# A change to a kernel

A Trainium2 kernel in Tile for eight cores. Each change is traced through the code before it is run; then its result is given, and at the end why.

## The inputs

From the reference program:

~~~python
kernel_name = 'mk_recurrent_d1_jaxref_r4_894da2'
_drawn_inputs = setup_float32
def setup_float32(seed: int=0):
    np.random.seed(seed)
    _w = jnp.asarray
    def _L0_attn_setup():
        import jax, jax.numpy as jnp
        import numpy as np
        HIDDEN = 512
        KEY = 512
        EPS = 1e-05
        key = jax.random.key(0)
        k1, k2, k3 = jax.random.split(key, 3)
        B, S = (4, 512)
        x = jax.random.normal(k1, (B, S, HIDDEN), dtype=jnp.float32)
        bq = 1.0 / np.sqrt(HIDDEN)
        qkv = jax.random.uniform(k2, (HIDDEN, KEY * 3), minval=-bq, maxval=bq, dtype=jnp.float32)
        bo = 1.0 / np.sqrt(KEY)
        o_proj = jax.random.uniform(k3, (KEY, HIDDEN), minval=-bo, maxval=bo, dtype=jnp.float32)
        gamma = jnp.ones((HIDDEN,), dtype=jnp.float32)
        beta = jnp.zeros((HIDDEN,), dtype=jnp.float32)
        return {'x': x, 'qkv': qkv, 'o_proj': o_proj, 'gamma': gamma, 'beta': beta}
    _L0_attn_in = _L0_attn_setup()
    def _L0_ffn_setup():
        import jax, jax.numpy as jnp
        import numpy as np
        from jax import lax
        E = 8
        K = 2
        D = 512
        H = 352
        NS = 2
        B, T = (2, 512)
        EPS = 1e-20
        HS = H * NS
        def _silu(v):
            return v * jax.nn.sigmoid(v)
        key = jax.random.key(0)
        ks = jax.random.split(key, 8)
        s = 0.02
        return {'x': jax.random.normal(ks[0], (B, T, D), jnp.float32), 'router_w': jax.random.normal(ks[1], (E, D), jnp.float32) * 0.006, 'wg': jax.random.normal(ks[2], (E, D, H), jnp.float32) * s, 'wu': jax.random.normal(ks[3], (E, D, H), jnp.float32) * s, 'wd': jax.random.normal(ks[4], (E, H, D), jnp.float32) * s, 'sg': jax.random.normal(ks[5], (D, HS), jnp.float32) * s, 'su': jax.random.normal(ks[6], (D, HS), jnp.float32) * s, 'sd': jax.random.normal(ks[7], (HS, D), jnp.float32) * s}
    _L0_ffn_in = _L0_ffn_setup()
    _d = {'L0_attn_x': _L0_attn_in['x'], 'L0_attn_qkv': _L0_attn_in['qkv'], 'L0_attn_o_proj': _L0_attn_in['o_proj'], 'L0_attn_gamma': _L0_attn_in['gamma'], 'L0_attn_beta': _L0_attn_in['beta'], 'L0_ffn_router_w': _L0_ffn_in['router_w'], 'L0_ffn_wg': _L0_ffn_in['wg'], 'L0_ffn_wu': _L0_ffn_in['wu'], 'L0_ffn_wd': _L0_ffn_in['wd'], 'L0_ffn_sg': _L0_ffn_in['sg'], 'L0_ffn_su': _L0_ffn_in['su'], 'L0_ffn_sd': _L0_ffn_in['sd']}
    _x0 = _d['L0_attn_x']
    _d['L0_attn_x'] = jax.random.normal(jax.random.fold_in(jax.random.key(0), 1), (4, 1024, 512), dtype=_x0.dtype)
    del _x0
    return _d
def setup_float32(seed=0):
    import zlib
    import numpy as np
    out = dict(_drawn_inputs(seed))
    spreads = {'L0_attn_gamma': (1.0, 0.6), 'L0_attn_beta': (0.0, 0.8)}
    factors = {'L0_attn_qkv': 8.0,
     'L0_attn_o_proj': 8.0,
     'L0_ffn_router_w': 4.543,
     'L0_ffn_wg': 3.986,
     'L0_ffn_wu': 3.902,
     'L0_ffn_wd': 3.905}
    for name, (base, spread) in spreads.items():
        noise = np.random.default_rng([zlib.crc32(name.encode()), seed]).standard_normal(out[name].shape)
        drawn = base * np.exp(spread * noise) if base else spread * noise
        out[name] = jnp.asarray(drawn.astype(out[name].dtype))
    for name, factor in factors.items():
        out[name] = (out[name] * factor).astype(out[name].dtype)
    return out
def setup_inputs():
    return {k: jnp.asarray(v).astype(jnp.bfloat16) for k, v in setup_float32(0).items()}
~~~

## The kernel

This version passes the check below.

~~~python
import numpy as np
import concourse.bass as bass
import concourse.tile as tile
from concourse import mybir
from concourse.libnrt import (
    PhysicalAddress,
    get_dma_mask_from_physical,
    logical_to_physical_core_id,
)
from concourse.masks import make_identity
BF = mybir.dt.bfloat16
FH = mybir.dt.float16
F32 = mybir.dt.float32
ALU = mybir.AluOpType
ACT = mybir.ActivationFunctionType
PSUM = bass.MemoryType.PSUM
P = 128
D = 512
KT = 4
E = 8
H = 352
HS = 704
NJ = 4
EPS = 1e-5
NEG = -1e30
SCALE = 1.0 / float(np.sqrt(512.0))
HT = [(0, 128), (128, 128), (256, 96)]
C = 176
NS = C * E
NT = NS // 128
BIG = 65536.0
DX = D + E
ST = [(i * 128, min(128, HS - i * 128)) for i in range(6)]
def input_shard_spec():
    return {"L0_attn_x": (("core_a", "core_b"), None, None)}
def kernel(tc, ins, outs):
    nc = tc.nc
    x = ins["L0_attn_x"]
    qkv = ins["L0_attn_qkv"]
    out = outs[0]
    pid = nc.sync.partition_id()
    half = nc.sync.snap(pid % 2)
    half2 = nc.sync.snap(1 - half)
    hsel_tab = nc.inline_tensor(
        np.stack([np.full((P, 1), NEG, np.float32), np.zeros((P, 1), np.float32)])
    )
    xd = nc.dram_tensor("xd_slots", [NS, DX], FH)
    yd = nc.dram_tensor("yd_slots", [NS, D], BF)
    with (
        tc.sbuf_pool(name="const", bufs=1) as cp,
        tc.sbuf_pool(name="work", bufs=2) as wp,
        tc.tile_pool(name="ps1", bufs=8, space=PSUM) as ps1,
    ):
        xv = x[0].rearrange("(j h p) d -> h p j d", j=NJ, h=2, p=P)
        x_own = [cp.tile([P, D], BF, name=f"x_own{j}") for j in range(NJ)]
        x_oth = cp.tile([P, NJ, D], BF, name="x_oth")
        for j in range(NJ):
            nc.sync.dma_start(out=x_own[j][:], in_=xv[bass.ds(half, 1), :, j, :].rearrange("o p d -> (o p) d"))
        rw_sb = cp.tile([E, D], BF, name="rw_sb")
        nc.scalar.dma_start(out=rw_sb[:], in_=ins["L0_ffn_router_w"][:, :])
        zt = cp.tile([P, DX], FH, name="zt")
        nc.vector.memset(zt[:], 0.0)
        sg = cp.tile([P, KT, HS], BF, name="sg", tag="L0")
        su = cp.tile([P, KT, HS], BF, name="su", tag="L1")
        sd = cp.tile([P, 6, D], BF, name="sd", tag="L2")
        nc.sync.dma_start(out=sg[:], in_=ins["L0_ffn_sg"].rearrange("(k p) h -> p k h", p=P))
        nc.sync.dma_start(out=su[:], in_=ins["L0_ffn_su"].rearrange("(k p) h -> p k h", p=P))
        nc.sync.dma_start(out=x_oth[:], in_=xv[bass.ds(half2, 1)].rearrange("o p j d -> (o p) j d"))
        nc.sync.dma_start(out=sd[:, 0:5, :], in_=ins["L0_ffn_sd"][0:640, :].rearrange("(k p) h -> p k h", p=P))
        nc.sync.dma_start(out=sd[0:64, 5, :], in_=ins["L0_ffn_sd"][640:704, :])
        zero = nc.sync.dma_start(out=xd.ap().rearrange("(t p) d -> p t d", p=P),
                                 in_=zt[:].unsqueeze(1).broadcast_to([P, NT, DX]))
        hsel = cp.tile([P, 1], F32, name="hsel")
        nc.sync.dma_start(out=hsel[:], in_=hsel_tab[bass.ds(half, 1)].rearrange("o p c -> (o p) c"))
        gam = cp.tile([P, KT], BF, name="gam")
        bet = cp.tile([P, KT], BF, name="bet")
        with nc.allow_non_contiguous_dma(reason="tiny"):
            nc.sync.dma_start(out=gam[:], in_=ins["L0_attn_gamma"].rearrange("(k p) -> p k", p=P))
            nc.sync.dma_start(out=bet[:], in_=ins["L0_attn_beta"].rearrange("(k p) -> p k", p=P))
        wqkv = cp.tile([P, KT, 3 * D], BF, name="wqkv")
        nc.sync.dma_start(out=wqkv[:], in_=qkv.rearrange("(k p) h -> p k h", p=P))
        wg, wu, wd = [], [], []
        for e in range(E):
            g_ = cp.tile([P, KT, H], BF, name="wg_", tag="wg", bufs=3)
            u_ = cp.tile([P, KT, H], BF, name="wu_", tag="wu", bufs=3)
            d_ = cp.tile([P, 3, D], BF, name="wd_", tag="wd", bufs=3)
            wg.append(g_); wu.append(u_); wd.append(d_)
        def load_expert(e):
            nc.sync.dma_start(out=wg[e][:], in_=ins["L0_ffn_wg"][e].rearrange("(k p) h -> p k h", p=P))
            nc.sync.dma_start(out=wu[e][:], in_=ins["L0_ffn_wu"][e].rearrange("(k p) h -> p k h", p=P))
            nc.sync.dma_start(out=wd[e][:, 0:2, :], in_=ins["L0_ffn_wd"][e, 0:256, :].rearrange("(k p) h -> p k h", p=P))
            nc.sync.dma_start(out=wd[e][0:96, 2, :], in_=ins["L0_ffn_wd"][e, 256:352, :])
        for e in range(3):
            load_expert(e)
        idb = cp.tile([P, P], BF, name="idb")
        make_identity(nc, idb[:])
        idh = cp.tile([P, P], FH, name="idh")
        nc.vector.tensor_copy(idh[:], idb[:])
        mhalf = cp.tile([P, NJ], F32, name="mhalf")
        nc.gpsimd.memset(mhalf[:], -0.5)
        tri = cp.tile([P, P], BF, name="tri")
        nc.gpsimd.memset(tri[:], 1.0)
        nc.gpsimd.affine_select(
            out=tri[:], in_=tri[:], compare_op=ALU.is_gt, fill=0.0,
            base=0, pattern=[[1, P]], channel_multiplier=-1,
        )
        ones = cp.tile([P, P], BF, name="ones")
        nc.gpsimd.memset(ones[:], 1.0)
        ioe_i = cp.tile([P, E], mybir.dt.int32, name="ioe_i")
        nc.gpsimd.iota(ioe_i[:], pattern=[[1, E]], base=0, channel_multiplier=0)
        ioe = cp.tile([P, E], F32, name="ioe")
        ioc = cp.tile([P, E], F32, name="ioc")
        nc.vector.tensor_copy(ioe[:], ioe_i[:])
        nc.vector.tensor_scalar(out=ioc[:], in0=ioe[:], scalar1=float(C), scalar2=None, op0=ALU.mult)
        xs = cp.tile([P, NJ, DX], FH, name="xs")
        xn = xs[:, :, 0:D]
        gates = xs[:, :, D:]
        xh = cp.tile([P, 2 * NJ, D], FH, name="xh")
        def stats(xt, which):
            mv = cp.tile([P, NJ, 2], F32, name=f"mv{which}")
            ve = cp.tile([P, NJ, 2], F32, name=f"ve{which}")
            rr = cp.tile([P, NJ, 2], F32, name=f"rr{which}")
            nb = cp.tile([P, NJ], F32, name=f"nb{which}")
            for j in range(NJ):
                st = wp.tile([P, 6], F32, name="st", bufs=4)
                nc.vector.bn_stats(st[:], xt(j))
                nc.vector.bn_aggr(mv[:, j, :], st[:])
                nc.vector.tensor_scalar(out=ve[:, j, 0:1], in0=mv[:, j, 1:2], scalar1=EPS, scalar2=None, op0=ALU.add)
                nc.vector.tensor_scalar(out=ve[:, j, 1:2], in0=mv[:, j, 1:2], scalar1=1.0 + EPS, scalar2=EPS * EPS, op0=ALU.mult, op1=ALU.add)
                if which == 0:
                    nc.gpsimd.tensor_tensor(out=rr[:, j, :], in0=ve[:, j, :], in1=mhalf[:, 0:2], op=ALU.pow)
                    nc.vector.tensor_scalar(
                        out=xn[:, j, :], in0=xt(j), scalar1=mv[:, j, 0:1], scalar2=rr[:, j, 0:1],
                        op0=ALU.subtract, op1=ALU.mult)
            if which == 1:
                nc.gpsimd.tensor_tensor(out=rr[:, :, 1], in0=ve[:, :, 1], in1=mhalf[:], op=ALU.pow)
            return mv, rr, nb
        def second(xt, which, mv, rr, nb):
            nc.vector.scalar_tensor_tensor(out=nb[:], in0=mv[:, :, 0], scalar=-1.0, in1=rr[:, :, 1], op0=ALU.mult, op1=ALU.mult)
            for j in range(NJ):
                nc.scalar.activation(xh[:, 2 * j + which, :], xt(j), ACT.Identity, scale=rr[:, j, 1:2], bias=nb[:, j : j + 1])
        def transp(dst, src, ident, dt, eng):
            pt = ps1.tile([P, KT, P], dt, name="pt", tag="mm")
            for k in range(KT):
                nc.tensor.transpose(pt[:, k, :], src[:, k * P : (k + 1) * P], ident)
            if eng == "v":
                nc.vector.tensor_copy(dst, pt[:])
            else:
                nc.scalar.copy(dst, pt[:])
        rwT = cp.tile([P, KT, E], BF, name="rwT")
        pw = ps1.tile([P, KT, E], BF, name="pw", tag="mm")
        for k in range(KT):
            nc.tensor.transpose(pw[:, k, :], rw_sb[:, k * P : (k + 1) * P], idb[0:E, 0:E])
        nc.scalar.copy(rwT[:], pw[:])
        xrT = cp.tile([P, KT, NJ * P], BF, name="xrT", tag="a4")
        for j in range(NJ):
            transp(xrT[:, :, j * P : (j + 1) * P], x_own[j], idb[:], BF, "s")
        plg = ps1.tile([P, NJ + 1, E], F32, name="plg", tag="mm")
        for j in range(NJ):
            for k in range(KT):
                nc.tensor.matmul(plg[:, j, :], lhsT=xrT[:, k, j * P : (j + 1) * P], rhs=rwT[:, k, :],
                                 start=(k == 0), stop=(k == KT - 1))
        for k in range(KT):
            nc.tensor.matmul(plg[:, NJ, :], lhsT=ones[:], rhs=rwT[:, k, :], start=(k == 0), stop=(k == KT - 1))
        own = lambda j: x_own[j][:]
        mv0, rr0, nb0 = stats(own, 0)
        r10 = rr0[:, :, 0]
        xnT = cp.tile([P, KT, NJ * P], FH, name="xnT", tag="b4")
        for j in range(NJ):
            transp(xnT[:, :, j * P : (j + 1) * P], xn[:, j, :], idh[:], FH, "s")
        acc = cp.tile([P, NJ, D], BF, name="acc")
        hS = cp.tile([P, 6, NJ * P], BF, name="hS", tag="L3")
        def shared_up(i):
            o, n = ST[i]
            gu = [ps1.tile([P, D], F32, name="gu", tag="mm") for _ in range(2)]
            for s, w in ((0, sg), (1, su)):
                for k in range(KT):
                    nc.tensor.matmul(gu[s][0:n, :], lhsT=w[:, k, o : o + n], rhs=xnT[:, k, :],
                                     start=(k == 0), stop=(k == KT - 1))
            sl = wp.tile([P, D], BF, name="sl")
            nc.scalar.activation(sl[0:n, :], gu[0][0:n, :], ACT.Silu)
            nc.vector.tensor_tensor(out=hS[0:n, i, :], in0=sl[0:n, :], in1=gu[1][0:n, :], op=ALU.mult)
        shared_up(0)
        sumw = cp.tile([P, E], F32, name="sumw")
        nc.scalar.copy(sumw[:], plg[:, NJ, :])
        lg = cp.tile([P, NJ, E], F32, name="lg")
        lg2 = cp.tile([P, NJ, E], F32, name="lg2")
        nmr = cp.tile([P, NJ], F32, name="nmr")
        SH = [P, NJ, E]
        nc.vector.scalar_tensor_tensor(out=nmr[:], in0=mv0[:, :, 0], scalar=-1.0, in1=r10, op0=ALU.mult, op1=ALU.mult)
        nc.vector.tensor_tensor(out=lg[:], in0=plg[:, 0:NJ, :], in1=r10.unsqueeze(2).broadcast_to(SH), op=ALU.mult)
        nc.vector.tensor_tensor(out=lg2[:], in0=sumw[:].unsqueeze(1).broadcast_to(SH), in1=nmr[:].unsqueeze(2).broadcast_to(SH), op=ALU.mult)
        nc.vector.tensor_tensor(out=lg[:], in0=lg[:], in1=lg2[:], op=ALU.add)
        top = cp.tile([P, NJ, 8], F32, name="top")
        idx = cp.tile([P, NJ, 8], mybir.dt.uint32, name="idx")
        for j in range(NJ):
            nc.vector.max(top[:, j, :], lg[:, j, :])
        for j in range(NJ):
            nc.vector.max_index(idx[:, j, :], top[:, j, :], lg[:, j, :])
        idf = cp.tile([P, 2, NJ], F32, name="idf")
        nc.vector.tensor_copy(idf[:].rearrange("p s j -> p j s"), idx[:, :, 0:2])
        oh = cp.tile([P, 2, NJ, E], F32, name="oh")
        nc.vector.tensor_tensor(
            out=oh[:].rearrange("p s j e -> p (s j) e"),
            in0=idf[:].rearrange("p s j -> p (s j)").unsqueeze(2).broadcast_to([P, 2 * NJ, E]),
            in1=ioe[:].unsqueeze(1).broadcast_to([P, 2 * NJ, E]), op=ALU.is_equal)
        mm_ = cp.tile([P, NJ, E], BF, name="mm_")
        nc.vector.tensor_tensor(out=mm_[:], in0=oh[:, 0], in1=oh[:, 1], op=ALU.add)
        shared_up(1)
        prk = ps1.tile([P, NJ, E], F32, name="prk", tag="mm")
        nc.tensor.matmul(prk[:], lhsT=tri[:], rhs=mm_[:], start=True, stop=False)
        for j in range(NJ - 1):
            nc.tensor.matmul(prk[:, j + 1 :, :], lhsT=ones[:],
                             rhs=mm_[:, j : j + 1, :].broadcast_to([P, NJ - 1 - j, E]),
                             start=False, stop=(j == NJ - 2))
        ovf = cp.tile([P, NJ, E], F32, name="ovf")
        nc.vector.tensor_scalar(out=ovf[:], in0=prk[:], scalar1=float(C), scalar2=BIG, op0=ALU.is_ge, op1=ALU.mult)
        nc.vector.tensor_tensor(out=ovf[:], in0=ovf[:], in1=prk[:], op=ALU.add)
        nc.vector.tensor_tensor(out=ovf[:], in0=ovf[:], in1=ioc[:].unsqueeze(1).broadcast_to([P, NJ, E]), op=ALU.add)
        for s in range(2):
            nc.vector.tensor_tensor(out=oh[:, s], in0=oh[:, s], in1=ovf[:], op=ALU.mult)
        sf = cp.tile([P, 2, NJ], F32, name="sf")
        nc.vector.tensor_reduce(out=sf[:], in_=oh[:], axis=mybir.AxisListType.X, op=ALU.add)
        slot = cp.tile([P, 2, NJ], mybir.dt.int32, name="slot")
        nc.vector.tensor_copy(slot[:], sf[:])
        ssum = cp.tile([P, NJ], F32, name="ssum")
        ex = cp.tile([P, NJ, E], F32, name="ex")
        ev = cp.tile([P, NJ, E], F32, name="ev")
        den = cp.tile([P, NJ], F32, name="den")
        nc.vector.tensor_tensor(out=ev[:], in0=lg[:], in1=top[:, :, 0:1].broadcast_to(SH), op=ALU.subtract)
        nc.scalar.activation(ex[:], ev[:], ACT.Exp)
        nc.vector.tensor_reduce(out=ssum[:], in_=ex[:], axis=mybir.AxisListType.X, op=ALU.add)
        nc.vector.tensor_tensor(out=ex[:], in0=ex[:], in1=mm_[:], op=ALU.mult)
        nc.vector.tensor_reduce(out=den[:], in_=ex[:], axis=mybir.AxisListType.X, op=ALU.add)
        nc.vector.scalar_tensor_tensor(out=den[:], in0=ssum[:], scalar=1e-20, in1=den[:], op0=ALU.mult, op1=ALU.add)
        nc.vector.reciprocal(den[:], den[:])
        nc.vector.tensor_scalar(out=den[:], in0=den[:], scalar1=0.5, scalar2=None, op0=ALU.mult)
        nc.vector.tensor_tensor(out=gates, in0=ex[:], in1=den[:].unsqueeze(2).broadcast_to(SH), op=ALU.mult)
        scat = []
        def dispatch(j):
            for s in range(2):
                d = nc.gpsimd.indirect_dma_start(
                    out=xd.ap(), out_offset=bass.IndirectOffsetOnAxis(ap=slot[:, s, j : j + 1], axis=0),
                    in_=xs[:, j, :], in_offset=None, bounds_check=NS - 1, oob_is_err=False)
                for o in scat:
                    tc.declare_no_dep(d.ins, o.ins, reason="slots are distinct")
                scat.append(d)
        oth = lambda j: x_oth[:, j, :]
        dispatch(0)
        dispatch(1)
        shared_up(2)
        mv1, rr1, nb1 = stats(oth, 1)
        dispatch(2)
        dispatch(3)
        for i in range(3, 6):
            shared_up(i)
        for j in range(NJ):
            py = ps1.tile([P, D], F32, name="py", tag="mm")
            for i, (o, n) in enumerate(ST):
                nc.tensor.matmul(py[:], lhsT=hS[0:n, i, j * P : (j + 1) * P], rhs=sd[0:n, i, :],
                                 start=(i == 0), stop=(i == len(ST) - 1))
            nc.scalar.activation(acc[:, j, :], py[:], ACT.Copy, scale=0.5)
        land = [cp.tile([P, 7, D], BF, name=f"land{j}", tag=f"L{j}") for j in range(NJ)]
        for j in range(NJ):
            nc.gpsimd.memset(land[j][:], 0.0)
        yg = [cp.tile([P, 2, D], BF, name=f"yg{j}") for j in range(NJ)]
        for j in range(NJ):
            nc.gpsimd.tensor_copy(yg[j][:], land[j][:, 0:2, :])
        second(own, 0, mv0, rr0, nb0)
        second(oth, 1, mv1, rr1, nb1)
        gamf = cp.tile([P, KT], F32, name="gamf")
        betf = cp.tile([P, KT], F32, name="betf")
        nc.vector.tensor_copy(gamf[:], gam[:])
        nc.vector.tensor_copy(betf[:], bet[:])
        mask = cp.tile([P, 2 * P], BF, name="mask")
        nc.gpsimd.memset(mask[:], 0.0)
        nc.gpsimd.affine_select(
            out=mask[:, 0:P], in_=mask[:, 0:P], compare_op=ALU.is_ge, fill=NEG,
            base=0, pattern=[[-1, P]], channel_multiplier=1,
        )
        nc.vector.tensor_scalar(out=mask[:, P:], in0=mask[:, P:], scalar1=hsel[:], scalar2=None, op0=ALU.add)
        xhT = cp.tile([P, KT, 2 * NJ * P], FH, name="xhT")
        for t in range(2 * NJ):
            transp(xhT[:, :, t * P : (t + 1) * P], xh[:, t, :], idh[:], FH, "v" if t % 2 else "s")
        wkT = cp.tile([P, KT, D], BF, name="wkT", tag="a4")
        for t in range(KT):
            transp(wkT[:, :, t * P : (t + 1) * P], wqkv[:, t, D : 2 * D], idb[:], BF, "s")
        xg = cp.tile([P, KT, NJ * P], FH, name="xg")
        xho = xhT[:].rearrange("p k (j s q) -> p k j s q", s=2, q=P)
        for k in range(KT):
            nc.vector.tensor_scalar(out=xg[:, k, :].rearrange("p (j q) -> p j q", q=P), in0=xho[:, k, :, 0, :],
                                    scalar1=gamf[:, k : k + 1], scalar2=betf[:, k : k + 1], op0=ALU.mult, op1=ALU.add)
        qT = cp.tile([P, KT, NJ * P], FH, name="qT", tag="b4")
        q2 = cp.tile([P, KT, NJ * P], FH, name="q2")
        for t in range(KT):
            pq = ps1.tile([P, D], F32, name="pq", tag="mm")
            for k in range(KT):
                nc.tensor.matmul(pq[:], lhsT=wqkv[:, k, t * P : (t + 1) * P], rhs=xg[:, k, :], start=(k == 0), stop=(k == KT - 1))
            nc.scalar.activation(qT[:, t, :], pq[:], ACT.Copy, scale=SCALE)
        for t in range(KT):
            pq = ps1.tile([P, D], F32, name="pq", tag="mm")
            for k in range(KT):
                nc.tensor.matmul(pq[:], lhsT=wkT[:, k, t * P : (t + 1) * P], rhs=qT[:, k, :], start=(k == 0), stop=(k == KT - 1))
            nc.vector.tensor_scalar(out=q2[:, t, :], in0=pq[:], scalar1=gamf[:, t : t + 1], scalar2=None, op0=ALU.mult)
        CH = C // 2
        xe = [cp.tile([P, 2, DX], FH, name="xe", tag="xe", bufs=3) for e in range(E)]
        ge = [cp.tile([P, 2], F32, name=f"ge{e}") for e in range(E)]
        xeT = [cp.tile([P, KT, C], FH, name="xeT", tag="xeT", bufs=4) for e in range(E)]
        for e in range(E):
            nc.sync.dma_start(out=xe[e][0:CH], in_=xd.ap()[e * C : (e + 1) * C, :].rearrange("(s p) d -> p s d", s=2))
        for e in range(3, E):
            load_expert(e)
        wo = cp.tile([P, KT, D], BF, name="wo")
        nc.sync.dma_start(out=wo[:], in_=ins["L0_attn_o_proj"].rearrange("(k p) h -> p k h", p=P))
        def xpose(e):
            for s in range(2):
                pt = ps1.tile([P, KT, CH], FH, name="pte", tag="mm")
                for k in range(KT):
                    nc.tensor.transpose(pt[:, k, :], xe[e][0:CH, s, k * P : (k + 1) * P], idh[0:CH, 0:CH])
                if s == 0:
                    nc.vector.tensor_copy(xeT[e][:, :, 0:CH], pt[:])
                else:
                    nc.scalar.copy(xeT[e][:, :, CH:C], pt[:])
            nc.vector.tensor_copy(ge[e][0:CH, :], xe[e][0:CH, :, D + e])
        def expert(e):
            hT = wp.tile([P, 3, C], BF, name="hT")
            for i, (o, n) in enumerate(HT):
                gu = ps1.tile([P, 2, C], F32, name="gue", tag="mm")
                for s, w in ((0, wg[e]), (1, wu[e])):
                    for k in range(KT):
                        nc.tensor.matmul(gu[0:n, s, :], lhsT=w[:, k, o : o + n], rhs=xeT[e][:, k, :],
                                         start=(k == 0), stop=(k == KT - 1))
                sl = wp.tile([P, C], BF, name="sle")
                nc.scalar.activation(sl[0:n, :], gu[0:n, 0, :], ACT.Silu)
                nc.vector.tensor_tensor(out=hT[0:n, i, :], in0=sl[0:n, :], in1=gu[0:n, 1, :], op=ALU.mult)
            ys = wp.tile([P, 2, D], BF, name="ys")
            for s in range(2):
                py = ps1.tile([P, D], F32, name="pye", tag="mm")
                for i, (o, n) in enumerate(HT):
                    nc.tensor.matmul(py[0:CH, :], lhsT=hT[0:n, i, s * CH : (s + 1) * CH], rhs=wd[e][0:n, i, :],
                                     start=(i == 0), stop=(i == 2))
                if s == 0:
                    nc.vector.tensor_scalar(out=ys[0:CH, s, :], in0=py[0:CH, :], scalar1=ge[e][0:CH, s : s + 1], scalar2=None, op0=ALU.mult)
                else:
                    nc.scalar.activation(ys[0:CH, s, :], py[0:CH, :], ACT.Copy, scale=ge[e][0:CH, s : s + 1])
            nc.sync.dma_start(out=yd.ap()[e * C : (e + 1) * C, :].rearrange("(s p) d -> p s d", s=2), in_=ys[0:CH, :, :])
        A = [dict() for _ in range(NJ)]
        def scores(j):
            W = 256 * (j + 1)
            a = A[j]
            a["sc"] = []
            for c0 in range(0, W, D):
                n = min(D, W - c0)
                sc = ps1.tile([P, D], F32, name="sc", tag="mm")
                a["sc"].append((sc, c0, n))
                last = c0 + n == W
                for k in range(KT):
                    nc.tensor.matmul(sc[:, 0:n], lhsT=q2[:, k, j * P : (j + 1) * P], rhs=xhT[:, k, c0 : c0 + n],
                                     start=(k == 0), stop=(k == KT - 1))
                    if last and k == 0:
                        nc.tensor.matmul(sc[:, n - 256 : n], lhsT=idb[:], rhs=mask[:], start=False, stop=False)
        def softmax(j):
            a = A[j]
            W = 256 * (j + 1)
            m = len(a["sc"])
            nm = wp.tile([P, 2], F32, name="nm")
            l = wp.tile([P, 2], F32, name="l")
            pr = wp.tile([P, 8 * P], FH, name="pr")
            for i, (sc, c0, n) in enumerate(a["sc"]):
                nc.vector.tensor_reduce(out=nm[:, i : i + 1], in_=sc[:, 0:n], axis=mybir.AxisListType.X, op=ALU.max, negate=True)
            if m == 2:
                nc.vector.tensor_tensor(out=nm[:, 0:1], in0=nm[:, 0:1], in1=nm[:, 1:2], op=ALU.min)
            for i, (sc, c0, n) in enumerate(a["sc"]):
                nc.scalar.activation(pr[:, c0 : c0 + n], sc[:, 0:n], ACT.Exp, bias=nm[:, 0:1], accum_out=l[:, i : i + 1])
            if m == 2:
                nc.vector.tensor_tensor(out=l[:, 0:1], in0=l[:, 0:1], in1=l[:, 1:2], op=ALU.add)
            nc.vector.reciprocal(l[:, 0:1], l[:, 0:1])
            nc.vector.tensor_scalar(out=pr[:, 0:W], in0=pr[:, 0:W], scalar1=l[:, 0:1], scalar2=None, op0=ALU.mult)
            a["pr"] = pr
        def ptrans(j):
            a = A[j]
            W = 256 * (j + 1)
            pT = ps1.tile([P, 8 * P], FH, name="pT", tag="mm")
            for t in range(2 * (j + 1)):
                nc.tensor.transpose(pT[:, t * P : (t + 1) * P], a["pr"][:, t * P : (t + 1) * P], idh[:])
            a["pTs"] = wp.tile([P, 8 * P], FH, name="pTs")
            nc.scalar.copy(a["pTs"][:, 0:W], pT[:, 0:W])
        def context(j):
            a = A[j]
            nb = 2 * (j + 1)
            pc = ps1.tile([P, KT, P], F32, name="pc", tag="mm")
            a["ctx"] = wp.tile([P, KT, P], FH, name="ctx")
            for k in range(KT):
                for t in range(nb):
                    nc.tensor.matmul(pc[:, k, :], lhsT=xh[:, t, k * P : (k + 1) * P], rhs=a["pTs"][:, t * P : (t + 1) * P],
                                     start=(t == 0), stop=(t == nb - 1))
            for k in range(KT):
                nc.scalar.activation(a["ctx"][:, k, :], pc[:, k, :], ACT.Identity, scale=gamf[:, k : k + 1], bias=betf[:, k : k + 1])
        def vproj(j):
            a = A[j]
            pv = ps1.tile([P, KT, P], F32, name="pv", tag="mm")
            for t in range(KT):
                for k in range(KT):
                    nc.tensor.matmul(pv[:, t, :], lhsT=wqkv[:, k, 2 * D + t * P : 2 * D + (t + 1) * P], rhs=a["ctx"][:, k, :],
                                     start=(k == 0), stop=(k == KT - 1))
            a["cv"] = wp.tile([P, KT, P], BF, name="cv")
            nc.scalar.copy(a["cv"][:], pv[:])
        fins = [cp.tile([P, D], BF, name=f"fin{j}") for j in range(NJ)]
        gg = [cp.tile([P, D], FH, name=f"gg{j}") for j in range(NJ)]
        uu = [cp.tile([P, D], FH, name=f"uu{j}") for j in range(NJ)]
        def oproj(j):
            a = A[j]
            po = ps1.tile([P, D], F32, name="po", tag="mm")
            for k in range(KT):
                nc.tensor.matmul(po[:], lhsT=a["cv"][:, k, :], rhs=wo[:, k, :], start=(k == 0), stop=(k == KT - 1))
            s_ = wp.tile([P, D], FH, name="s_")
            nc.vector.tensor_tensor(out=s_[:], in0=po[:], in1=gg[j][:], op=ALU.mult)
            nc.vector.tensor_tensor(out=fins[j][:], in0=s_[:], in1=uu[j][:], op=ALU.add)
        def gather(j):
            for s in range(2):
                nc.gpsimd.indirect_dma_start(
                    out=yg[j][:, s, :], out_offset=None, in_=yd.ap(),
                    in_offset=bass.IndirectOffsetOnAxis(ap=slot[:, s, j : j + 1], axis=0),
                    bounds_check=NS - 1, oob_is_err=False)
        def combine(j):
            for s in range(2):
                nc.vector.tensor_tensor(out=acc[:, j, :], in0=yg[j][:, s, :], in1=acc[:, j, :], op=ALU.add)
            th = wp.tile([P, D], FH, name="th")
            nc.scalar.activation(th[:], acc[:, j, :], ACT.Tanh)
            nc.vector.scalar_tensor_tensor(out=gg[j][:], in0=th[:], scalar=1.0, in1=acc[:, j, :], op0=ALU.add, op1=ALU.mult)
            nc.vector.tensor_tensor(out=uu[j][:], in0=gg[j][:], in1=xn[:, j, :], op=ALU.mult)
            nc.vector.tensor_tensor(out=uu[j][:], in0=uu[j][:], in1=x_own[j][:], op=ALU.add)
        xpose(0)
        for e in range(E):
            if e + 1 < E:
                xpose(e + 1)
            expert(e)
        for j in (3, 2, 1, 0):
            gather(j)
        ov = out.rearrange("b (j h p) d -> j p b h d", j=NJ, h=2, p=P)
        scores(3); softmax(3); scores(2); softmax(2)
        ptrans(3); scores(1); context(3); combine(3); softmax(1); ptrans(2)
        vproj(3); context(2); oproj(3)
        combine(2); scores(0); softmax(0); vproj(2); ptrans(1); context(1); oproj(2)
        combine(1); ptrans(0); vproj(1); context(0); oproj(1)
        combine(0); vproj(0); oproj(0)
        with tc.collective(replica_groups=[list(range(8))], shared_outs=[t[:] for t in land], sems=NJ) as cc:
            for j in reversed(range(NJ)):
                for arm in tc.SwitchCoreId([mybir.EngineType.Pool]):
                    me = arm.logical % 8
                    if me == 0:
                        if j == NJ - 1:
                            cc.wait_entry_barrier(synchronizes=[t[:] for t in land])
                        tot = 0
                        for r in range(1, 8):
                            sp = logical_to_physical_core_id(arm.logical + r, arm.node_id_4, trn_type="TRN2")
                            tot += bin(get_dma_mask_from_physical(sp, arm.pa.phys)).count("1")
                        cc.wait_inc(cc.sems[j], tot, acquire=[land[j][:]])
                    else:
                        dst = logical_to_physical_core_id(arm.logical - me, arm.node_id_4, trn_type="TRN2")
                        pa = PhysicalAddress.from_phys(dst, node_id=arm.node_id_4)
                        cc.remote_dma(
                            land[j][:, me - 1, :], fins[j][:], remote_sem=cc.sems[j],
                            pid=pa.pnc, routing_id=pa.rid,
                            dma_engine_mask=get_dma_mask_from_physical(arm.pa.phys, dst),
                        )
                nc.sync.dma_start(out=ov[j][:, 0, 0, :], in_=fins[j][:])
                nc.sync.dma_start(out=ov[j][:, 0, 1, :], in_=land[j][:, 0, :])
                for b in range(1, 4):
                    nc.sync.dma_start(out=ov[j][:, b, :, :], in_=land[j][:, 2 * b - 1 : 2 * b + 1, :])
~~~

## The check

Each version is built for the chip and then run in the instruction-level simulator with its race detector on. The run must end, and the outputs must be finite and agree with the reference within bounds. A version can fail by a data race, a semaphore race, a deadlock, NaN or inf, wrong values, a read of memory that it has not written, or a refusal by the build. The simulator fills memory that was never written with NaN and refuses most reads of bytes that still belong to an earlier tile. Tile gives a tile its slot at its first write; tiles of one tag take their slots in the order in which the code first writes them, while other ready work may be reordered; a deadlock over slots is found when the kernel is built.

## Change 1, to the kernel above

~~~diff
--- before.py
+++ after.py
@@ -41,6 +41,7 @@
     pid = nc.sync.partition_id()
     half = nc.sync.snap(pid % 2)
     half2 = nc.sync.snap(1 - half)
+    c64 = nc.sync.snap(pid * 64)
     hsel_tab = nc.inline_tensor(
         np.stack([np.full((P, 1), NEG, np.float32), np.zeros((P, 1), np.float32)])
     )
@@ -70,6 +71,15 @@
         nc.sync.dma_start(out=sd[0:64, 5, :], in_=ins["L0_ffn_sd"][640:704, :])
         zero = nc.sync.dma_start(out=xd.ap().rearrange("(t p) d -> p t d", p=P),
                                  in_=zt[:].unsqueeze(1).broadcast_to([P, NT, DX]))
+        wq = cp.tile([P, KT, D], BF, name="wq")
+        wv = cp.tile([P, KT, D], BF, name="wv")
+        wks = cp.tile([64, D], BF, name="wks")
+        wos = cp.tile([P, KT, 64], BF, name="wos")
+        nc.sync.dma_start(out=wks[:], in_=qkv[bass.ds(c64, 64), D : 2 * D])
+        nc.sync.dma_start(out=wq[:], in_=qkv[:, 0:D].rearrange("(k p) h -> p k h", p=P))
+        nc.sync.dma_start(out=wv[:], in_=qkv[:, 2 * D :].rearrange("(k p) h -> p k h", p=P))
+        with nc.allow_non_contiguous_dma(reason="64-column slice"):
+            nc.sync.dma_start(out=wos[:], in_=ins["L0_attn_o_proj"][:, bass.ds(c64, 64)].rearrange("(k p) h -> p k h", p=P))
         hsel = cp.tile([P, 1], F32, name="hsel")
         nc.sync.dma_start(out=hsel[:], in_=hsel_tab[bass.ds(half, 1)].rearrange("o p c -> (o p) c"))
         gam = cp.tile([P, KT], BF, name="gam")
@@ -77,8 +87,6 @@
         with nc.allow_non_contiguous_dma(reason="tiny"):
             nc.sync.dma_start(out=gam[:], in_=ins["L0_attn_gamma"].rearrange("(k p) -> p k", p=P))
             nc.sync.dma_start(out=bet[:], in_=ins["L0_attn_beta"].rearrange("(k p) -> p k", p=P))
-        wqkv = cp.tile([P, KT, 3 * D], BF, name="wqkv")
-        nc.sync.dma_start(out=wqkv[:], in_=qkv.rearrange("(k p) h -> p k h", p=P))
         wg, wu, wd = [], [], []
         for e in range(E):
             g_ = cp.tile([P, KT, H], BF, name="wg_", tag="wg", bufs=3)
@@ -254,6 +262,32 @@
         dispatch(3)
         for i in range(3, 6):
             shared_up(i)
+        wqT = cp.tile([P, KT, D], BF, name="wqT", tag="a4")
+        wvT = cp.tile([P, KT, D], BF, name="wvT")
+        wksT = cp.tile([P, KT, 64], BF, name="wksT")
+        mine = cp.tile([P, 2 * KT, 64], FH, name="mine")
+        every = cp.tile([P, 8, 2 * KT, 64], FH, name="every")
+        pk = ps1.tile([P, KT, 64], BF, name="pk", tag="mm")
+        for k in range(KT):
+            nc.tensor.transpose(pk[:, k, :], wks[:, k * P : (k + 1) * P], idb[0:64, 0:64])
+        nc.vector.tensor_copy(wksT[:], pk[:])
+        for t in range(KT):
+            transp(wqT[:, :, t * P : (t + 1) * P], wq[:, t, :], idb[:], BF, "v")
+        for t in range(KT):
+            transp(wvT[:, :, t * P : (t + 1) * P], wv[:, t, :], idb[:], BF, "s")
+        pm = ps1.tile([P, 2 * KT, 64], F32, name="pm", tag="mm")
+        for t in range(KT):
+            for k in range(KT):
+                nc.tensor.matmul(pm[:, t, :], lhsT=wqT[:, k, t * P : (t + 1) * P], rhs=wksT[:, k, :], start=(k == 0), stop=(k == KT - 1))
+        for t in range(KT):
+            for k in range(KT):
+                nc.tensor.matmul(pm[:, KT + t, :], lhsT=wvT[:, k, t * P : (t + 1) * P], rhs=wos[:, k, :], start=(k == 0), stop=(k == KT - 1))
+        nc.vector.tensor_scalar(out=mine[:, 0:KT], in0=pm[:, 0:KT], scalar1=SCALE, scalar2=None, op0=ALU.mult)
+        nc.vector.tensor_copy(mine[:, KT:], pm[:, KT:])
+        with tc.collective(replica_groups=[list(range(8))], shared_outs=[every[:]], sems=1) as cc:
+            cc.remote_dma_broadcast_einops(every[:].rearrange("p r k c -> p r (k c)"), mine[:].rearrange("p k c -> p (k c)"),
+                                           remote_sem=cc.sems[0], repeat="R p f -> S p R f")
+            cc.wait_inc(cc.sems[0], 16, acquire=[every[:]])
         for j in range(NJ):
             py = ps1.tile([P, D], F32, name="py", tag="mm")
             for i, (o, n) in enumerate(ST):
@@ -282,26 +316,12 @@
         xhT = cp.tile([P, KT, 2 * NJ * P], FH, name="xhT")
         for t in range(2 * NJ):
             transp(xhT[:, :, t * P : (t + 1) * P], xh[:, t, :], idh[:], FH, "v" if t % 2 else "s")
-        wkT = cp.tile([P, KT, D], BF, name="wkT", tag="a4")
-        for t in range(KT):
-            transp(wkT[:, :, t * P : (t + 1) * P], wqkv[:, t, D : 2 * D], idb[:], BF, "s")
         xg = cp.tile([P, KT, NJ * P], FH, name="xg")
         xho = xhT[:].rearrange("p k (j s q) -> p k j s q", s=2, q=P)
         for k in range(KT):
             nc.vector.tensor_scalar(out=xg[:, k, :].rearrange("p (j q) -> p j q", q=P), in0=xho[:, k, :, 0, :],
                                     scalar1=gamf[:, k : k + 1], scalar2=betf[:, k : k + 1], op0=ALU.mult, op1=ALU.add)
-        qT = cp.tile([P, KT, NJ * P], FH, name="qT", tag="b4")
         q2 = cp.tile([P, KT, NJ * P], FH, name="q2")
-        for t in range(KT):
-            pq = ps1.tile([P, D], F32, name="pq", tag="mm")
-            for k in range(KT):
-                nc.tensor.matmul(pq[:], lhsT=wqkv[:, k, t * P : (t + 1) * P], rhs=xg[:, k, :], start=(k == 0), stop=(k == KT - 1))
-            nc.scalar.activation(qT[:, t, :], pq[:], ACT.Copy, scale=SCALE)
-        for t in range(KT):
-            pq = ps1.tile([P, D], F32, name="pq", tag="mm")
-            for k in range(KT):
-                nc.tensor.matmul(pq[:], lhsT=wkT[:, k, t * P : (t + 1) * P], rhs=qT[:, k, :], start=(k == 0), stop=(k == KT - 1))
-            nc.vector.tensor_scalar(out=q2[:, t, :], in0=pq[:], scalar1=gamf[:, t : t + 1], scalar2=None, op0=ALU.mult)
         CH = C // 2
         xe = [cp.tile([P, 2, DX], FH, name="xe", tag="xe", bufs=3) for e in range(E)]
         ge = [cp.tile([P, 2], F32, name=f"ge{e}") for e in range(E)]
@@ -310,8 +330,6 @@
             nc.sync.dma_start(out=xe[e][0:CH], in_=xd.ap()[e * C : (e + 1) * C, :].rearrange("(s p) d -> p s d", s=2))
         for e in range(3, E):
             load_expert(e)
-        wo = cp.tile([P, KT, D], BF, name="wo")
-        nc.sync.dma_start(out=wo[:], in_=ins["L0_attn_o_proj"].rearrange("(k p) h -> p k h", p=P))
         def xpose(e):
             for s in range(2):
                 pt = ps1.tile([P, KT, CH], FH, name="pte", tag="mm")
@@ -322,8 +340,9 @@
                 else:
                     nc.scalar.copy(xeT[e][:, :, CH:C], pt[:])
             nc.vector.tensor_copy(ge[e][0:CH, :], xe[e][0:CH, :, D + e])
-        def expert(e):
-            hT = wp.tile([P, 3, C], BF, name="hT")
+        hTs = {}
+        def expert_up(e):
+            hT = hTs[e] = wp.tile([P, 3, C], BF, name="hT")
             for i, (o, n) in enumerate(HT):
                 gu = ps1.tile([P, 2, C], F32, name="gue", tag="mm")
                 for s, w in ((0, wg[e]), (1, wu[e])):
@@ -333,6 +352,8 @@
                 sl = wp.tile([P, C], BF, name="sle")
                 nc.scalar.activation(sl[0:n, :], gu[0:n, 0, :], ACT.Silu)
                 nc.vector.tensor_tensor(out=hT[0:n, i, :], in0=sl[0:n, :], in1=gu[0:n, 1, :], op=ALU.mult)
+        def expert_down(e):
+            hT = hTs[e]
             ys = wp.tile([P, 2, D], BF, name="ys")
             for s in range(2):
                 py = ps1.tile([P, D], F32, name="pye", tag="mm")
@@ -396,15 +417,6 @@
                                      start=(t == 0), stop=(t == nb - 1))
             for k in range(KT):
                 nc.scalar.activation(a["ctx"][:, k, :], pc[:, k, :], ACT.Identity, scale=gamf[:, k : k + 1], bias=betf[:, k : k + 1])
-        def vproj(j):
-            a = A[j]
-            pv = ps1.tile([P, KT, P], F32, name="pv", tag="mm")
-            for t in range(KT):
-                for k in range(KT):
-                    nc.tensor.matmul(pv[:, t, :], lhsT=wqkv[:, k, 2 * D + t * P : 2 * D + (t + 1) * P], rhs=a["ctx"][:, k, :],
-                                     start=(k == 0), stop=(k == KT - 1))
-            a["cv"] = wp.tile([P, KT, P], BF, name="cv")
-            nc.scalar.copy(a["cv"][:], pv[:])
         fins = [cp.tile([P, D], BF, name=f"fin{j}") for j in range(NJ)]
         gg = [cp.tile([P, D], FH, name=f"gg{j}") for j in range(NJ)]
         uu = [cp.tile([P, D], FH, name=f"uu{j}") for j in range(NJ)]
@@ -412,7 +424,7 @@
             a = A[j]
             po = ps1.tile([P, D], F32, name="po", tag="mm")
             for k in range(KT):
-                nc.tensor.matmul(po[:], lhsT=a["cv"][:, k, :], rhs=wo[:, k, :], start=(k == 0), stop=(k == KT - 1))
+                nc.tensor.matmul(po[:], lhsT=a["ctx"][:, k, :], rhs=every[:, :, KT + k, :], start=(k == 0), stop=(k == KT - 1))
             s_ = wp.tile([P, D], FH, name="s_")
             nc.vector.tensor_tensor(out=s_[:], in0=po[:], in1=gg[j][:], op=ALU.mult)
             nc.vector.tensor_tensor(out=fins[j][:], in0=s_[:], in1=uu[j][:], op=ALU.add)
@@ -430,20 +442,31 @@
             nc.vector.scalar_tensor_tensor(out=gg[j][:], in0=th[:], scalar=1.0, in1=acc[:, j, :], op0=ALU.add, op1=ALU.mult)
             nc.vector.tensor_tensor(out=uu[j][:], in0=gg[j][:], in1=xn[:, j, :], op=ALU.mult)
             nc.vector.tensor_tensor(out=uu[j][:], in0=uu[j][:], in1=x_own[j][:], op=ALU.add)
+        def q2proj():
+            for t in range(KT):
+                pq = ps1.tile([P, D], F32, name="pq", tag="mm")
+                for k in range(KT):
+                    nc.tensor.matmul(pq[:], lhsT=every[:, 2 * t : 2 * t + 2, k, :], rhs=xg[:, k, :], start=(k == 0), stop=(k == KT - 1))
+                nc.vector.tensor_scalar(out=q2[:, t, :], in0=pq[:], scalar1=gamf[:, t : t + 1], scalar2=None, op0=ALU.mult)
         xpose(0)
         for e in range(E):
             if e + 1 < E:
                 xpose(e + 1)
-            expert(e)
+            expert_up(e)
+            if e == 4:
+                q2proj()
+            if e == E - 1:
+                scores(3)
+            expert_down(e)
         for j in (3, 2, 1, 0):
             gather(j)
         ov = out.rearrange("b (j h p) d -> j p b h d", j=NJ, h=2, p=P)
-        scores(3); softmax(3); scores(2); softmax(2)
-        ptrans(3); scores(1); context(3); combine(3); softmax(1); ptrans(2)
-        vproj(3); context(2); oproj(3)
-        combine(2); scores(0); softmax(0); vproj(2); ptrans(1); context(1); oproj(2)
-        combine(1); ptrans(0); vproj(1); context(0); oproj(1)
-        combine(0); vproj(0); oproj(0)
+        softmax(3); scores(2); softmax(2)
+        ptrans(3); scores(1); softmax(1); context(3); ptrans(2); scores(0); softmax(0)
+        context(2); combine(3); oproj(3)
+        ptrans(1); combine(2); oproj(2); context(1); ptrans(0); context(0)
+        combine(1); oproj(1)
+        combine(0); oproj(0)
         with tc.collective(replica_groups=[list(range(8))], shared_outs=[t[:] for t in land], sems=NJ) as cc:
             for j in reversed(range(NJ)):
                 for arm in tc.SwitchCoreId([mybir.EngineType.Pool]):
~~~

### Trace

**Step 1. The hunks, in order.**
- `c64 = snap(pid * 64)`: a register offset.
- `wq`, `wv`, `wks`, `wos`: const tiles with four sync loads.
- `wqkv` and its load are removed.
- New block after `shared_up(5)`: `wqT` (tag a4), `wvT`, `wksT`, `mine`, `every`; PSUM tiles `pk`, eight `pt`, `pm`, all tag mm; a collective with one semaphore and a wait of 16.
- `wkT` (a4), `qT` (b4), the old projections, `wo` and `vproj`/`cv` are removed.
- `expert` is split into up and down through `hTs`.
- `oproj` reads `ctx` and `every[:, :, KT + k, :]`.
- `q2proj` is added at e == 4, `scores(3)` moves between up(7) and down(7), and the tail is reordered.

**Step 2. Slices.** With pid 0..7, `c64` runs 0, 64, …, 448. `qkv[bass.ds(c64, 64), D:2*D]` ends at row 512 for pid 7, in bounds. `wks` is [64, 512], filled completely. `wos` takes the same 64 columns of `o_proj` as [128, 4, 64], inside an allowance for non-contiguous access. Each new tile is loaded under its own name before its first read.

**Step 3. Is the algebra the same?** The old path formed q = Wqᵀx·SCALE, then Wk q. `wqT[h, k, i]` holds Wq transposed and `wksT[h, k, r]` holds Wk transposed for this core's 64 rows. `pm[:, t, :]` sums over h in four k trips, so it is M[i, r] = Σ Wq[i,h]·Wk[r,h], i in block t. SCALE is applied once, in `mine[:, 0:KT]`. With `every[p, R, k, c]` = M[128k+p, 64R+c], `every[:, 2 * t : 2 * t + 2, k, :]` gives 128 columns: r = 0..127 for t=0, 256..383 for t=2, 384..511 for t=3. Contracting with `xg[:, k, :]` over i gives q2 rows of block t, and `gamf[:, t]` follows as before. Correct.

The second half is Wv·Wo: `wvT` supplies Σh, and `every[:, :, KT + k, :]` is [128, 8, 64], 512 output columns in order of R. `ctx` carries gamma and beta, so the old v-then-o chain is reproduced.

**Step 4. Magnitudes and dtypes.** Drawn weights are about ±0.354, so a 512-term product has spread about 0.9, and the scaled half about 0.04. Both fit fp16. Matmul pairs are BF×BF for `pm` and FH×FH for `q2proj` and `oproj`. Each transpose output has its input's dtype. The rounding of q and v to intermediates is replaced by one fp16 rounding of the product, which suggests no loss of accuracy.

**Step 5. PSUM.** `pm` is 8·64·4 = 2048 bytes, one bank. Could a later `start=True` spoil an earlier group there? The Trainium skill's PSUM page says it clears the bits of the bank, not the data. Group t is finished before t+1 opens, in TensorE program order, and is never added to again. `pk` is [128, 4, 64] BF, 512 bytes, with even contiguous runs. Its input is [64, 128] and its identity is 64 by 64: legal. `q2proj` fills one bank per `pq`.

**Step 6. Operand legality.** The stationary `[128, 2, 64]` has steps of 512 and 1 elements inside each partition, dim 0 being the partition. The moving `[128, 8, 64]` has the same form. VectorE reads `pm` as its only PSUM tensor input. No GpSimd instruction takes PSUM.

**Step 7. Tags.** a4: `xrT`, then `wqT`; the last readers of `xrT` are the `plg` matmuls, far earlier in the code. b4 now holds only `xnT`. `every` has its own tag, so no earlier tile lived there and a peer's early write overwrites nothing of this core's.

**Step 8. Collective.** Each core sends 1024 bytes per partition from `mine` to slot R of all eight cores, by `"R p f -> S p R f"`. Does slot R match `c64`? The group is `list(range(8))`, so rank equals pid if the library numbers by position. The wait is 16. The old gather sums engine-mask bits per sender, so a remote DMA counts its engines; two engines for each of eight destinations would use sixteen, and each receiver would get 8·2 = 16. The library lines that fix this count are left out.

No `wait_entry_barrier` is written here, while the last collective writes one only in the arm of core 0, which sends nothing. There the sending arms print none either, so the absence in an all-sender collective has the same form; the lines inside the send are left out. `acquire=[every[:]]` makes the readers of `every` depend on the wait. `mine` is never rewritten after the send.

**Step 9. Can the Pool wait form a cycle?** `mine` depends on weight loads, transposes and matmuls, none of which needs another core. Pool work after the wait (land memsets, gathers) feeds nothing before it. All cores run the same block, so every sender reaches its send.

**Step 10. Work-pool slots in the new tail, bufs=2.**
- `pr`: 3, 2, then 1 needs `ptrans(3)`, which is earlier; 0 needs `ptrans(2)`, earlier.
- `pTs`: 3, 2, then 1 needs `context(3)`; 0 needs `context(2)`. Both are earlier.
- `ctx`: 3, 2, then 1 needs `oproj(3)`; 0 needs `oproj(2)`. The line `ptrans(1); combine(2); oproj(2); context(1); ptrans(0); context(0)` puts `oproj(2)` before both.
- `hT`: up(e) and down(e) alternate, at most two live.
- PSUM: `scores(3)` holds two of eight banks through down(7), leaving six for two `pye` tiles.

**Step 11. Moved reads.** `q2proj` at e == 4 precedes `scores(3)` at e == 7, and it reads `xg` and `gamf`, written before the expert loop. `scores(3)` needs `xhT` and `mask`, also earlier. Each `combine(j)` precedes `oproj(j)`, so `gg` and `uu` are written first. Gathers still follow every `expert_down`, the writer of `yd`. Of the removed loads, `wo` sat at the end of the sync loads, and no other line waited on it.

**Step 12. Space.** Removed: 12288 + 4096 + 2048 = 18432 bytes. Added: 4096·3 + 1024 + 512 + 512 + 1024 + 8192 = 23552. Growth is 5120 bytes on a total near 185 KiB, against about 208 usable.

**Step 13. Weighing.** No fault follows from the printed lines. The riskiest new access is the remote write into `every`, closed by `cc.wait_inc(cc.sems[0], 16, acquire=[every[:]])` if the broadcast raises 16 per receiver. A wrong count would hang or race. The slot orders and the algebra close. The forecast is a pass.

Verdict before the run: it passes the check (chance of passing: 77 in 100).

### Result

The version was refused by the build.

~~~text
AssertionError: matmul: the stationary operand (lhsT) lowers to [[4096, 128], [512, 2], [1, 64]], which must be a [K, M] pattern with exactly one free dimension (got 3 dims including the partition dim); slice or rearrange lhsT so its free dims merge (the compiler back end: "RHS AP can only have one free dimension")
~~~

## Trying a fix

The message says that a stationary operand has two free dimensions, [512, 2] and [1, 64], beside [4096, 128]. One partition of `every` holds 8·8·64 = 4096 elements and one rank's slot 8·64 = 512. So the operand is `every[:, 2 * t : 2 * t + 2, k, :]` in `q2proj`, the line of the change at fault: two runs of 64 columns from two slots, 512 apart, cannot merge. Step 6 described these steps and called them legal. A repair can supply 128 adjacent columns per block while each sender still fills its own slot. A local repack after arrival does this and leaves the broadcast and its count alone. `oproj` reads the same split rows as its moving operand, against a flat `po[:]`. That operand is not the one refused, but the same repack makes it flat too.

~~~diff
--- before.py
+++ after.py
@@ -268,4 +268,5 @@
         mine = cp.tile([P, 2 * KT, 64], FH, name="mine")
         every = cp.tile([P, 8, 2 * KT, 64], FH, name="every")
+        packed = cp.tile([P, 2 * KT, D], FH, name="packed")
         pk = ps1.tile([P, KT, 64], BF, name="pk", tag="mm")
         for k in range(KT):
@@ -425,5 +426,5 @@
             po = ps1.tile([P, D], F32, name="po", tag="mm")
             for k in range(KT):
-                nc.tensor.matmul(po[:], lhsT=a["ctx"][:, k, :], rhs=every[:, :, KT + k, :], start=(k == 0), stop=(k == KT - 1))
+                nc.tensor.matmul(po[:], lhsT=a["ctx"][:, k, :], rhs=packed[:, KT + k, :], start=(k == 0), stop=(k == KT - 1))
             s_ = wp.tile([P, D], FH, name="s_")
             nc.vector.tensor_tensor(out=s_[:], in0=po[:], in1=gg[j][:], op=ALU.mult)
@@ -444,8 +445,9 @@
             nc.vector.tensor_tensor(out=uu[j][:], in0=uu[j][:], in1=x_own[j][:], op=ALU.add)
         def q2proj():
+            nc.vector.tensor_copy(packed[:].rearrange("p k (r c) -> p k r c", c=64), every[:].rearrange("p r k c -> p k r c"))
             for t in range(KT):
                 pq = ps1.tile([P, D], F32, name="pq", tag="mm")
                 for k in range(KT):
-                    nc.tensor.matmul(pq[:], lhsT=every[:, 2 * t : 2 * t + 2, k, :], rhs=xg[:, k, :], start=(k == 0), stop=(k == KT - 1))
+                    nc.tensor.matmul(pq[:], lhsT=packed[:, k, t * P : (t + 1) * P], rhs=xg[:, k, :], start=(k == 0), stop=(k == KT - 1))
                 nc.vector.tensor_scalar(out=q2[:, t, :], in0=pq[:], scalar1=gamf[:, t : t + 1], scalar2=None, op0=ALU.mult)
         xpose(0)
~~~

Column 64R + c of row k in `packed` is `every[p, R, k, c]`, so the stationary slice has 128 adjacent columns and one free dimension. The copy is the only reader of `every`, so it waits for the 16 counts, and the matmuls follow it. It adds 8192 bytes to a total near 185 KiB, below about 208. The refusal came while the code was being traced, so slots, races and the broadcast itself are still untested; that is the larger risk. Chance of passing: 80 in 100.

The patched version passed the check.

The run confirms that flat operands from `packed` pass the build and that the outputs agree with the reference; the patched version was not run on a chip. The patch cures the fault for the check and keeps the exchange. It costs 8192 bytes per partition and one VectorE copy between arrival and the matmuls of `q2proj`. The need of repacking the second half for `oproj` is unproven.

## Why change 1 failed

The deciding rule comes from the message: without a DoubleRow mode, the free dimensions of a stationary operand have to merge into one. With an inner step of 1, two dimensions of more than one element each merge only when the outer step equals the length of the inner run, here 64. Before the change each `lhsT` was one run along the partition, such as `wqkv[:, k, t * P : (t + 1) * P]` or `idb[:]`, so no operand broke the rule.

On a chip. The build refuses this version, so no program exists and nothing reaches a chip.

The trace in hindsight. Step 6 went wrong: "The stationary `[128, 2, 64]` has steps of 512 and 1 elements inside each partition, dim 0 being the partition." It had the right steps and tested only the partition rule. "The moving `[128, 8, 64]` has the same form" treated the two roles alike. Every printed `lhsT` in the earlier kernel is a single run, while an `rhs` with more dimensions occurs in `mm_[:, j : j + 1, :].broadcast_to([P, NJ - 1 - j, E])`. That contrast marked the new `lhsT` as the untested form.

Step 9 assumed a Pool wait. `cc.wait_inc` by default executes nothing; this core's later accesses of `every` wait. Step 8 left the count open: each of eight senders adds 2 to a receiver, so 16 is right.

Step 12's growth of 5120 bytes recounts correctly, but its "near 185 KiB" was given without a sum. The patched version adds 8192 bytes to that growth and still builds.

To carry over. When a matmul's `lhsT` is replaced by a slice of a gathered tile, write out its step and count pairs and, without a DoubleRow mode, check that the free dims merge into one; an `rhs` with two free dims is no evidence for `lhsT`.
